# A change to a kernel

A Trainium2 kernel in Tile for eight cores. Each change is traced through the code before it is run; then its result is given, and at the end why.

## The inputs

From the reference program:

~~~python
kernel_name = 'mk_decoder_preln_d1_seqx_r4_0d1588'
~~~

The reference program's inputs, by name, type and shape, before any split over the cores:

~~~text
x: bfloat16 [4, 512, 256]
ctx_1024: bfloat16 [4, 512, 256]
fside_Bx1xSxS2_0: bfloat16 [4, 1, 512, 512]
L0_attn_Wq: bfloat16 [256, 256]
L0_attn_Wk: bfloat16 [256, 256]
L0_attn_Wv: bfloat16 [256, 256]
L0_attn_q_gamma: bfloat16 [16]
L0_attn_q_beta: bfloat16 [16]
L0_attn_k_gamma: bfloat16 [16]
L0_attn_k_beta: bfloat16 [16]
L0_attn_Wo: bfloat16 [256, 256]
L0_attn_bo: bfloat16 [256]
L0_xattn_Wq: bfloat16 [1024, 256]
L0_xattn_Wk: bfloat16 [1024, 256]
L0_xattn_Wv: bfloat16 [1024, 256]
L0_xattn_Wo: bfloat16 [256, 1024]
L0_ffn_gate_w: bfloat16 [256, 8]
L0_ffn_gate_up_w: bfloat16 [8, 256, 1024]
L0_ffn_down_w: bfloat16 [8, 512, 256]
~~~

## The kernel

This version passes the check below.

~~~python
import math
import numpy as np
import ml_dtypes
import concourse.bass as bass
import concourse.tile as tile
from concourse import mybir
from concourse.kernels.custom_comms.mesh import tile_mesh_allgather_device
F32 = mybir.dt.float32
BF = mybir.dt.bfloat16
U32 = mybir.dt.uint32
ALU = mybir.AluOpType
ACTF = mybir.ActivationFunctionType
AX = mybir.AxisListType
S, D, H, HD = 512, 256, 16, 16
EPS = 1e-5
SLOT_TILES = [[0, 3, 1, 2], [1, 2, 0, 3]]
def input_shard_spec():
    b = ("core_a", "core_b")
    return {
        "x": (b, None, None),
        "ctx_1024": (b, None, None),
        "fside_Bx1xSxS2_0": (b, None, None, None),
    }
def _host_tables():
    pos = np.arange(S, dtype=np.float32)[:, None]
    di = np.arange(0, HD, 2, dtype=np.float32) / HD
    theta = pos * np.exp(-di * math.log(10000.0)).astype(np.float32)
    cos = np.repeat(np.cos(theta), 2, axis=1)
    sin = np.repeat(np.sin(theta), 2, axis=1)
    sgn = np.concatenate([-np.ones(8), np.ones(8)]).astype(np.float32)[None, :]
    cs = np.stack([cos, sin * sgn], axis=1)
    t = np.zeros((2, 128, 4 * 2 * HD + 2), np.float32)
    for h in range(2):
        t[h, :, :128] = np.stack([cs[k * 128:(k + 1) * 128] for k in SLOT_TILES[h]], axis=1).reshape(128, 128)
    t[1, :, 128] = 1.0
    t[0, :, 129] = 1.0
    return t.reshape(256, -1)
def kernel(tc, ins, outs):
    nc = tc.nc
    V, A, G, T, SY = nc.vector, nc.scalar, nc.gpsimd, nc.tensor, nc.sync
    x_d = ins["x"][0]
    ctx_d = ins["ctx_1024"][0]
    mask_d = ins["fside_Bx1xSxS2_0"][0, 0]
    bf = ml_dtypes.bfloat16
    tab_c = nc.inline_tensor(_host_tables(), name="tab_c")
    chead = np.eye(128) - np.kron(np.eye(8), np.full((16, 16), 1 / 16.0))
    cst_c = nc.inline_tensor(np.concatenate([np.eye(128), chead, np.triu(np.ones((128, 128)))], 1).astype(bf), name="cst_c")
    iota_c = nc.inline_tensor(np.tile(np.arange(8, dtype=np.float32), (128, 1)), name="iota_c")
    A.preload_act_table_set("natural_log_exp_and_others")
    h = SY.partition_id() % 2
    offs = [h * 128, (3 - h) * 128, (1 - h) * 128, (2 + h) * 128]
    ha = A.partition_id() % 2
    offa = [ha * 128, (3 - ha) * 128, (1 - ha) * 128, (2 + ha) * 128]
    hg = G.partition_id() % 2
    offg = [hg * 128, (3 - hg) * 128, (1 - hg) * 128, (2 + hg) * 128]
    with tc.sbuf_pool(name="const", bufs=1) as cp, tc.sbuf_pool(name="work", bufs=2) as wp, \
            tc.psum_pool(name="ps", bufs=2) as pp:
        def ps_s():
            return pp.tile([128, 2, 512], F32, name="s")
        xs = cp.tile([128, 4, D], BF, name="xs")
        cst = cp.tile([128, 3, 128], BF, name="cst")
        wn = [cp.tile([128, 2, D], BF, name="wn%d" % i) for i in range(3)]
        tab = cp.tile([128, 130], F32, name="tab")
        gb = cp.tile([128, 4, HD], BF, name="gb")
        bo = cp.tile([128, D], BF, name="bo")
        iota = cp.tile([128, 8], F32, name="iota")
        gw = cp.tile([128, 2, 8], BF, name="gw")
        def load_w(eng, i, n):
            eng.dma_start(out=wn[i][:], in_=ins[n][:, :].rearrange("(t p) d -> p t d", p=128))
        def load_gb(eng, i, n):
            eng.dma_start(out=gb[:, i, :], in_=ins[n][:].unsqueeze(0).to_broadcast([128, HD]))
        SY.dma_start(out=xs[:, 0, :], in_=x_d[bass.ds(offs[0], 128), :])
        A.dma_start(out=cst[:].rearrange("p a b -> p (a b)"), in_=cst_c[:, :])
        load_w(G, 1, "L0_attn_Wv")
        load_w(SY, 0, "L0_attn_Wk")
        load_w(A, 2, "L0_attn_Wq")
        G.dma_start(out=xs[:, 2, :], in_=x_d[bass.ds(offg[2], 128), :])
        A.dma_start(out=tab[:], in_=tab_c[bass.ds(ha * 128, 128), :])
        load_gb(SY, 0, "L0_attn_k_gamma")
        load_gb(A, 2, "L0_attn_q_gamma")
        load_gb(SY, 1, "L0_attn_k_beta")
        load_gb(A, 3, "L0_attn_q_beta")
        A.dma_start(out=xs[:, 1, :], in_=x_d[bass.ds(offa[1], 128), :])
        G.dma_start(out=xs[:, 3, :], in_=x_d[bass.ds(offg[3], 128), :])
        G.dma_start(out=bo[:], in_=ins["L0_attn_bo"][:].unsqueeze(0).to_broadcast([128, D]))
        G.dma_start(out=iota[:], in_=iota_c[:, :])
        G.dma_start(out=gw[:], in_=ins["L0_ffn_gate_w"][:, :].rearrange("(k p) e -> p k e", p=128))
        def load_t(name, ap, rows, cols):
            t = cp.tile([128, cols // 128, rows], BF, name=name)
            SY.dma_start_transpose(out=t[:], in_=ap)
            return t
        ctxT = load_t("ctxT", ctx_d, S, D)
        xwkT = load_t("xwkT", ins["L0_xattn_Wk"][:, :], 1024, D)
        xwvT = load_t("xwvT", ins["L0_xattn_Wv"][:, :], 1024, D)
        mT = cp.tile([128, 4, 256], BF, name="mT")
        for s in range(2):
            SY.dma_start_transpose(out=mT[:, :, s * 128:(s + 1) * 128], in_=mask_d[bass.ds(offs[s], 128), :])
        woT = load_t("woT", ins["L0_attn_Wo"][:, :], D, D)
        xwqT = load_t("xwqT", ins["L0_xattn_Wq"][:, :], 1024, D)
        xwoT = load_t("xwoT", ins["L0_xattn_Wo"][:, :], D, 1024)
        wgu = cp.tile([128, 8, 2, 1024], BF, name="wgu")
        wdn = cp.tile([128, 8, 4, D], BF, name="wdn")
        for e in range(8):
            SY.dma_start(out=wgu[:, e], in_=ins["L0_ffn_gate_up_w"][e].rearrange("(k p) f -> p k f", p=128))
            SY.dma_start(out=wdn[:, e], in_=ins["L0_ffn_down_w"][e].rearrange("(k p) d -> p k d", p=128))
        ident, tri = cst[:, 0], cst[:, 2]
        wz = cp.tile([128, 512], BF, name="wz")
        V.memset(wz[:], 0.0)
        pw = pp.tile([128, 512], F32, name="o")
        for _ in range(14):
            T.matmul(pw[:], wz[:, 0:128], wz[:], start=True, stop=True)
        sel = tab[:, 128:130]
        wT = cp.tile([128, 2, 768], BF, name="wT")
        for kd in range(2):
            ps = ps_s()
            for i in range(3):
                for ot in range(2):
                    c = i * 256 + ot * 128
                    T.matmul(ps[:, c // 512, c % 512:c % 512 + 128], wn[i][:, ot, kd * 128:(kd + 1) * 128], cst[:, 0 if i == 1 else 1], start=True, stop=True)
            A.copy(out=wT[:, kd, :], in_=ps[:].rearrange("p a b -> p (a b)")[:, 0:768])
        rope = tab[:, 0:128].rearrange("p (s c i) -> p s c i", s=4, c=2)
        T1 = cp.tile([128, 4, 2, HD], BF, name="T1")
        T2 = cp.tile([128, 4, 2, HD], BF, name="T2")
        T3 = cp.tile([128, 4, 2, HD], F32, name="T3")
        T3b = cp.tile([128, 4, 2, HD], F32, name="T3b")
        T3p = cp.tile([128, 6, 4, 32], BF, name="T3p")
        T3T = cp.tile([128, 6, 128], BF, name="T3T")
        def rope_tables():
            G.memset(T3p[:], 0.0)
            cosv, sinv = rope[:, :, 0, :], rope[:, :, 1, :]
            for i in range(2):
                gam, bet = gb[:, 2 * i, :], gb[:, 2 * i + 1, :]
                b4 = [128, 4, HD]
                V.tensor_tensor(out=T1[:, :, i], in0=cosv, in1=gam.unsqueeze(1).to_broadcast(b4), op=ALU.mult)
                for half in range(2):
                    lo = slice(8 * half, 8 * half + 8)
                    gp = gam.rearrange("p (a two) -> p a two", two=2)[:, :, 1 - half].unsqueeze(1).to_broadcast([128, 4, 8])
                    bp = bet.rearrange("p (a two) -> p a two", two=2)[:, :, 1 - half].unsqueeze(1).to_broadcast([128, 4, 8])
                    V.tensor_tensor(out=T2[:, :, i, lo], in0=sinv[:, :, lo], in1=gp, op=ALU.mult)
                    V.tensor_tensor(out=T3b[:, :, i, lo], in0=sinv[:, :, lo], in1=bp, op=ALU.mult)
                V.tensor_tensor(out=T3[:, :, i], in0=cosv, in1=bet.unsqueeze(1).to_broadcast(b4), op=ALU.mult)
            V.tensor_tensor(out=T3[:], in0=T3[:], in1=T3b[:], op=ALU.add)
            V.tensor_copy(out=T3p[:, 0:4, :, 0:HD], in_=T3[:, :, 0].unsqueeze(2).to_broadcast([128, 4, 4, HD]))
            for dup in range(2):
                V.tensor_copy(out=T3p[:, 4:6, :, dup * HD:(dup + 1) * HD], in_=T3[:, 0:2, 1].unsqueeze(2).to_broadcast([128, 2, 4, HD]))
            pt = pp.tile([128, 8, 128], BF, name="t")
            for u in range(6):
                T.transpose(pt[:, u, :], T3p[:, u].rearrange("p j i -> p (j i)"), ident)
            A.copy(out=T3T[:], in_=pt[:, 0:6])
            yield
        kT = cp.tile([128, 4, 4, 128], BF, name="kT")
        qT = cp.tile([128, 4, 2, 128], BF, name="qT")
        vaug = cp.tile([128, 5, H, HD + 1], BF, name="vaug")
        G.memset(vaug[:, 0:3, :, HD:HD + 1], 1.0)
        G.tensor_copy(out=vaug[:, 3, :, HD], in_=sel[:, 1:2].to_broadcast([128, H]))
        G.tensor_copy(out=vaug[:, 4, :, HD], in_=sel[:, 0:1].to_broadcast([128, H]))
        xb = cp.tile([128, 2, D], F32, name="xb")
        last_k, last_ln = [None], [None]
        mhalf = cp.tile([128, 1], F32, name="mhalf")
        G.memset(mhalf[:], -0.5)
        def stats(src):
            st = wp.tile([128, 6], F32, name="st")
            mv = wp.tile([128, 2], F32, name="mv")
            rs = wp.tile([128, 2], F32, name="rs")
            V.bn_stats(out=st[:], in_=src)
            V.bn_aggr(out=mv[:], in_=st[:])
            V.tensor_scalar(out=rs[:, 1:2], in0=mv[:, 1:2], scalar1=EPS, scalar2=None, op0=ALU.add)
            G.tensor_tensor(out=rs[:, 0:1], in0=rs[:, 1:2], in1=mhalf[:], op=ALU.pow)
            return mv, rs
        def transpose_evac(dst, src, copy=V.tensor_copy):
            pt = pp.tile([128, 2, 128], BF, name="t")
            for k in range(2):
                T.transpose(pt[:, k, :], src[:, k * 128:(k + 1) * 128], ident)
            copy(out=dst, in_=pt[:])
        def phase_a(s):
            mv, rs = stats(xs[:, s, :])
            G.tensor_scalar(out=rs[:, 1:2], in0=mv[:, 1:2], scalar1=EPS, scalar2=EPS, op0=ALU.add, op1=ALU.mult)
            xc = wp.tile([128, D], BF, name="xc")
            V.tensor_scalar(out=xc[:], in0=xs[:, s, :], scalar1=mv[:, 0:1], scalar2=None, op0=ALU.subtract)
            xcT = wp.tile([128, 2, 128], BF, name="xcT")
            yield
            transpose_evac(xcT[:], xc, A.copy if s == 0 else V.tensor_copy)
            yield
            n = 2 if s < 2 else 1
            if n == 2:
                ps = ps_s()
            else:
                ps = pp.tile([128, 1, 512], F32, name="o")
            for k in range(2):
                T.matmul(ps[:, 0, :], xcT[:, k, :], wT[:, k, 0:512], start=(k == 0), stop=(k == 1))
            if n == 2:
                for k in range(2):
                    T.matmul(ps[:, 1, 0:256], xcT[:, k, :], wT[:, k, 512:768], start=(k == 0), stop=(k == 1))
            yield
            qk = ps[:, 0:n, 0:256].rearrange("p n (h i) -> p n h i", i=HD)
            sq = wp.tile([128, n, H, HD], BF, name="sq")
            A.activation(out=sq[:], in_=qk, func=ACTF.Square)
            ss = wp.tile([128, n, H], F32, name="ss")
            V.tensor_reduce(out=ss[:], in_=sq[:], axis=AX.X, op=ALU.add)
            yield
            A.activation(out=ss[:], in_=ss[:], func=ACTF.Ln, scale=1.0 / HD, bias=rs[:, 1:2])
            last_ln[0] = A.activation(out=ss[:], in_=ss[:], func=ACTF.Exp, scale=-0.5)
            vv = ps[:, 0, 256:512].rearrange("p (h i) -> p h i", i=HD)
            if s >= 2:
                rm = wp.tile([128, 1], F32, name="rm")
                G.tensor_tensor(out=rm[:], in0=rs[:, 0:1], in1=sel[:, s - 2:s - 1], op=ALU.mult)
                A.activation(out=vaug[:, 4 if s == 2 else 3, :, 0:HD], in_=vv, func=ACTF.Copy, scale=rm[:, 0:1])
            if s < 3:
                A.activation(out=vaug[:, s, :, 0:HD], in_=vv, func=ACTF.Copy, scale=rs[:, 0:1])
            yield
            qn = wp.tile([128, n, H, HD], BF, name="qn")
            V.tensor_tensor(out=qn[:], in0=qk, in1=ss[:].unsqueeze(3).to_broadcast([128, n, H, HD]), op=ALU.mult)
            kp = wp.tile([128, H, 32], BF, name="kp")
            qp = wp.tile([128, 2, H, HD], BF, name="qp")
            for i in range(n):
                d1 = kp[:, :, 0:HD] if i == 0 else qp[:, 0]
                V.tensor_tensor(out=d1, in0=qn[:, i], in1=T1[:, s, i].unsqueeze(1).to_broadcast([128, H, HD]), op=ALU.mult)
                for half in range(2):
                    lo = slice(8 * half, 8 * half + 8)
                    d2 = kp[:, :, HD + 8 * half:HD + 8 * half + 8] if i == 0 else qp[:, 1, :, lo]
                    V.tensor_tensor(
                        out=d2,
                        in0=qn[:, i].rearrange("p h (a two) -> p h a two", two=2)[:, :, :, 1 - half],
                        in1=T2[:, s, i, lo].unsqueeze(1).to_broadcast([128, H, 8]), op=ALU.mult)
                yield
            ptk = pp.tile([128, 4, 128], BF, name="t")
            for g in range(4):
                T.transpose(ptk[:, g, :], kp[:, 4 * g:4 * g + 4, :].rearrange("p j i -> p (j i)"), ident)
            V.tensor_tensor(out=kT[:, :, s, :], in0=ptk[:], in1=T3T[:, s].unsqueeze(1).to_broadcast([128, 4, 128]), op=ALU.add)
            if n == 2:
                yield
                qq = wp.tile([128, H, 2, HD], BF, name="qq")
                for dup in range(2):
                    V.tensor_tensor(out=qq[:, :, dup, :], in0=qp[:, 0], in1=qp[:, 1], op=ALU.add)
                yield
                ptq = pp.tile([128, 4, 128], BF, name="t")
                for g in range(4):
                    T.transpose(ptq[:, g, :], qq[:, 4 * g:4 * g + 4].rearrange("p j c i -> p (j c i)"), ident)
                V.tensor_tensor(out=qT[:, :, s, :], in0=ptq[:], in1=T3T[:, 4 + s].unsqueeze(1).to_broadcast([128, 4, 128]), op=ALU.add)
                G.tensor_tensor(out=xb[:, s], in0=xs[:, s, :], in1=bo[:], op=ALU.add)
        rz1 = cp.tile([128, 2, H], F32, name="rz1")
        rzx = cp.tile([128, 2, H], F32, name="rzx")
        BLOCKS = [[(0, 0, True), (2, 4, False)], [(0, 0, False), (1, 1, True), (2, 2, False), (3, 3, False)]]
        pos = [None, None]
        def pipelined(units, depth=1):
            queue = []
            for score, value in units:
                score()
                queue.append(value)
                if len(queue) > depth:
                    yield
                    queue.pop(0)()
                    yield
            for value in queue:
                value()
                yield
        def exp_mask():
            with tc.issue_after(last_k[0].ins):
                for s in range(2):
                    A.activation(out=em[:, s], in_=mT[:, :, s * 128:(s + 1) * 128], func=ACTF.Exp)
                    yield
        def self_attn(qs):
            blocks = BLOCKS[qs]
            nb = len(blocks)
            ng = 4 // nb
            po = pos[qs] = pp.tile([128, H, HD + 1], F32, name="o")
            def unit(gp, jp):
                pb = wp.tile([128, 2, ng, nb, 128], BF, name="pb%d" % qs, bufs=4)
                def score():
                    ps = ps_s()
                    pv = ps[:].rearrange("p j (g b q) -> p j g b q", g=ng, b=nb)
                    for gg in range(ng):
                        for b, (ks, vs, diag) in enumerate(blocks):
                            for jj in range(2):
                                r = 32 * (2 * jp + jj)
                                g = gp * ng + gg
                                T.matmul(pv[:, jj, gg, b, :], kT[r:r + 32, g, ks, :], qT[r:r + 32, g, qs, :], start=True, stop=True, tile_position=(r, 0))
                    A.activation(out=pb[:].rearrange("p j g b q -> p (j g b q)"), in_=ps[:].rearrange("p a b -> p (a b)"), func=ACTF.Exp, scale=0.25)
                    for b, (ks, vs, diag) in enumerate(blocks):
                        if diag:
                            w = pb[:, :, :, b, :].rearrange("p j g q -> p (j g) q") if ng > 1 else pb[:, :, 0, b, :]
                            V.tensor_tensor(out=w, in0=w, in1=tri.unsqueeze(1).to_broadcast([128, 2 * ng, 128]), op=ALU.mult)
                def value():
                    for jj in range(2):
                        for gg in range(ng):
                            hh = 4 * (gp * ng + gg) + 2 * jp + jj
                            for b, (ks, vs, diag) in enumerate(blocks):
                                first = gp == 0 and jp == 0 and jj == 0 and gg == 0 and b == 0
                                T.matmul(po[:, hh, :], pb[:, jj, gg, b, :], vaug[:, vs, hh, :], start=first, stop=(b == nb - 1), skip_group_check=True)
                return score, value
            yield from pipelined((unit(gp, jp) for gp in range(4 // ng) for jp in range(2)), depth=2)
        x1 = cp.tile([128, 2, D], F32, name="x1")
        qxT = cp.tile([128, 2, 8, 128], BF, name="qxT")
        def ln_T(src):
            mv, rs = stats(src)
            xn = wp.tile([128, D], BF, name="xn")
            V.tensor_scalar(out=xn[:], in0=src, scalar1=mv[:, 0:1], scalar2=rs[:, 0:1], op0=ALU.subtract, op1=ALU.mult)
            return xn
        def phase_c(s):
            po = pos[s]
            V.reciprocal(out=rz1[:, s], in_=po[:, :, HD])
            on = wp.tile([128, H, HD], BF, name="on")
            V.tensor_tensor(out=on[:], in0=po[:, :, 0:HD], in1=rz1[:, s].unsqueeze(2).to_broadcast([128, H, HD]), op=ALU.mult)
            yield
            onT = wp.tile([128, 2, 128], BF, name="onT")
            transpose_evac(onT[:], on[:].rearrange("p h i -> p (h i)"))
            yield
            py = pp.tile([128, D], F32, name="t")
            for k in range(2):
                T.matmul(py[:], onT[:, k, :], woT[:, k, :], start=(k == 0), stop=(k == 1))
            V.tensor_tensor(out=x1[:, s], in0=py[:], in1=xb[:, s], op=ALU.add)
            yield
            xn = ln_T(x1[:, s])
            yield
            xnT = wp.tile([128, 2, 128], BF, name="xnT")
            transpose_evac(xnT[:], xn)
            yield
            for hf in range(2):
                pq = pp.tile([128, 4, 128], F32, name="t")
                for et in range(4):
                    for k in range(2):
                        T.matmul(pq[:, et, :], xwqT[:, k, (4 * hf + et) * 128:(4 * hf + et + 1) * 128], xnT[:, k, :], start=(k == 0), stop=(k == 1))
                V.tensor_copy(out=qxT[:, s, 4 * hf:4 * hf + 4], in_=pq[:])
                yield
        em = cp.tile([128, 2, 4, 128], BF, name="em")
        kxT = cp.tile([128, 8, S], BF, name="kxT")
        vx = cp.tile([128, 4, H, 65], BF, name="vx")
        G.memset(vx[:, :, :, 64:65], 1.0)
        def cross_k():
            for ep in range(4):
                ps = ps_s()
                for e2 in range(2):
                    et = 2 * ep + e2
                    for k in range(2):
                        T.matmul(ps[:, e2, :], xwkT[:, k, et * 128:(et + 1) * 128], ctxT[:, k, :], start=(k == 0), stop=(k == 1))
                last_k[0] = A.copy(out=kxT[:, 2 * ep:2 * ep + 2, :], in_=ps[:])
                yield
        def cross_v():
            for kt in range(4):
                ps = ps_s()
                for hf in range(2):
                    for k in range(2):
                        T.matmul(ps[:, hf, :], ctxT[:, k, kt * 128:(kt + 1) * 128], xwvT[:, k, hf * 512:(hf + 1) * 512], start=(k == 0), stop=(k == 1))
                V.tensor_copy(out=vx[:, kt, :, 0:64], in_=ps[:].rearrange("p a (h i) -> p (a h) i", i=64))
                yield
        x2 = cp.tile([128, 2, D], F32, name="x2")
        last_exp, last_pool = [None], [None]
        def cross_attn(s):
            oT = wp.tile([128, 8, 128], BF, name="oT")
            pox = [None]
            def unit(hp):
                hq, h2 = hp // 2, hp % 2
                pb = wp.tile([128, 2, 4, 128], BF, name="pbx", bufs=4)
                def score():
                    ps = ps_s()
                    pv = ps[:].rearrange("p j (k q) -> p j k q", q=128)
                    for kt in range(4):
                        for jj in range(2):
                            r = 64 * jj
                            T.matmul(pv[:, jj, kt, :], kxT[r:r + 64, hp, kt * 128:(kt + 1) * 128], qxT[r:r + 64, s, hp, :], start=True, stop=True, tile_position=(r, 0))
                    last_exp[0] = A.activation(out=pb[:].rearrange("p j k q -> p (j k q)"), in_=ps[:].rearrange("p a b -> p (a b)"), func=ACTF.Exp)
                    if hp % 2:
                        V.tensor_tensor(out=pb[:, 0], in0=pb[:, 0], in1=em[:, s], op=ALU.mult)
                        last_pool[0] = G.tensor_tensor(out=pb[:, 1], in0=pb[:, 1], in1=em[:, s], op=ALU.mult)
                    else:
                        V.tensor_tensor(out=pb[:], in0=pb[:], in1=em[:, s].unsqueeze(1).to_broadcast([128, 2, 4, 128]), op=ALU.mult)
                def value():
                    if h2 == 0:
                        pox[0] = pp.tile([128, 512], F32, name="o")
                    po = pox[0][:, 0:260].rearrange("p (j i) -> p j i", i=65)
                    for jj in range(2):
                        for kt in range(4):
                            T.matmul(po[:, 2 * h2 + jj, :], pb[:, jj, kt, :], vx[:, kt, 2 * hp + jj, :], start=(h2 == 0 and jj == 0 and kt == 0), stop=(kt == 3), skip_group_check=True)
                    if h2 == 1:
                        rz = rzx[:, s, 4 * hq:4 * hq + 4]
                        V.reciprocal(out=rz, in_=po[:, :, 64])
                        on = wp.tile([128, 4, 64], BF, name="onx")
                        V.tensor_tensor(out=on[:], in0=po[:, :, 0:64], in1=rz.unsqueeze(2).to_broadcast([128, 4, 64]), op=ALU.mult)
                        late.append((hq, on, pox[0]))
                return score, value
            def drain_late():
                hq, on, bank = late.pop(0)
                pt = bank[:, 384:512].bitcast(BF).rearrange("p (k q) -> p k q", k=2)
                for k in range(2):
                    T.transpose(pt[:, k, :], on[:, 2 * k:2 * k + 2].rearrange("p j i -> p (j i)"), ident)
                V.tensor_copy(out=oT[:, 2 * hq:2 * hq + 2, :], in_=pt)
            late = []
            for k, _ in enumerate(pipelined((unit(hp) for hp in range(8)), depth=2)):
                if late:
                    drain_late()
                yield
            while late:
                drain_late()
                yield
            py = pp.tile([128, D], F32, name="t")
            for et in range(8):
                T.matmul(py[:], oT[:, et, :], xwoT[:, et, :], start=(et == 0), stop=(et == 7))
            V.tensor_tensor(out=x2[:, s], in0=py[:], in1=x1[:, s], op=ALU.add)
            yield
        gate = cp.tile([128, 2, 8], F32, name="gate")
        xnT3 = cp.tile([128, 2, 2, 128], BF, name="xnT3")
        yb = [cp.tile([128, D], BF, name="yb%d" % s) for s in range(2)]
        def phase_e(s):
            xn = ln_T(x2[:, s])
            yield
            transpose_evac(xnT3[:, s], xn)
            yield
        def router(s):
            pl = pp.tile([128, 8], F32, name="t")
            for k in range(2):
                T.matmul(pl[:], xnT3[:, s, k, :], gw[:, k, :], start=(k == 0), stop=(k == 1))
            lg = wp.tile([128, 8], F32, name="lg")
            V.tensor_copy(out=lg[:], in_=pl[:])
            mx = wp.tile([128, 8], F32, name="mx")
            ix = wp.tile([128, 8], U32, name="ix")
            V.max(out=mx[:], in_=lg[:])
            V.max_index(out=ix[:], in_max=mx[:], in_values=lg[:])
            ixf = wp.tile([128, 2], F32, name="ixf")
            V.tensor_copy(out=ixf[:], in_=ix[:, 0:2])
            w12 = wp.tile([128, 2], F32, name="w12")
            ee = wp.tile([128, 1], F32, name="ee")
            V.tensor_tensor(out=ee[:], in0=mx[:, 1:2], in1=mx[:, 0:1], op=ALU.subtract)
            A.activation(out=ee[:], in_=ee[:], func=ACTF.Tanh, scale=0.5)
            V.tensor_scalar(out=w12[:, 0:1], in0=ee[:], scalar1=-0.5, scalar2=0.5, op0=ALU.mult, op1=ALU.add)
            V.tensor_scalar(out=w12[:, 1:2], in0=ee[:], scalar1=0.5, scalar2=0.5, op0=ALU.mult, op1=ALU.add)
            ga = wp.tile([128, 2, 8], F32, name="ga")
            for i in range(2):
                V.tensor_scalar(out=ga[:, i], in0=iota[:], scalar1=ixf[:, i:i + 1], scalar2=w12[:, i:i + 1], op0=ALU.is_equal, op1=ALU.mult)
            V.tensor_tensor(out=gate[:, s], in0=ga[:, 0], in1=ga[:, 1], op=ALU.add)
            yield
        def experts(s):
            state = {}
            def unit(e):
                def up():
                    ps = ps_s()
                    pv = ps[:].rearrange("p u (f q) -> p u f q", q=128)
                    for u in range(2):
                        for f in range(4):
                            c0 = u * 512 + f * 128
                            for k in range(2):
                                T.matmul(pv[:, u, f, :], wgu[:, e, k, c0:c0 + 128], xnT3[:, s, k, :], start=(k == 0), stop=(k == 1))
                    sg = wp.tile([128, 512], BF, name="sg")
                    hT = state[e] = wp.tile([128, 512], BF, name="hT", bufs=3)
                    A.activation(out=sg[:], in_=ps[:, 0, :], func=ACTF.Silu)
                    V.tensor_tensor(out=hT[:], in0=sg[:], in1=ps[:, 1, :], op=ALU.mult)
                def down():
                    hT = state.pop(e)
                    pd = pp.tile([128, D], F32, name="o")
                    for f in range(4):
                        T.matmul(pd[:], hT[:, f * 128:(f + 1) * 128], wdn[:, e, f, :], start=(f == 0), stop=(f == 3))
                    dst = yb[s][:] if e == 7 else x2[:, s]
                    V.scalar_tensor_tensor(out=dst, in0=pd[:], scalar=gate[:, s, e:e + 1], in1=x2[:, s], op0=ALU.mult, op1=ALU.add)
                return up, down
            yield from pipelined((unit(e) for e in range(8)), depth=1)
        def gather(s):
            every = cp.tile([128, 8, D], BF, name="every%d" % s)
            tile_mesh_allgather_device(tc, every[:], yb[s][:], "R p f -> S p R f", replica_groups=[list(range(8))])
            for r in range(8):
                t = SLOT_TILES[r % 2][s]
                eng = SY if r % 2 else A
                eng.dma_start(out=outs[0][r // 2, t * 128:(t + 1) * 128, :], in_=every[:, r, :])
        def weave(*streams):
            live = [[g, rate, first, 0.0] for g, rate, first in streams]
            turn = 0
            while live:
                for x in list(live):
                    if turn >= x[2]:
                        x[3] += x[1]
                        while x[3] >= 1:
                            x[3] -= 1
                            if next(x[0], live) is live:
                                live.remove(x)
                                break
                turn += 1
        def chain(*gens):
            for g in gens:
                yield from g
        if True:
            weave((phase_a(0), 1, 0), (rope_tables(), 1, 2), (phase_a(2), 1, 1), (cross_k(), 0.5, 5), (phase_a(1), 1, 5), (phase_a(3), 1, 7))
            weave((self_attn(0), 1, 0), (cross_v(), 1, 0))
            weave((self_attn(1), 1, 0), (exp_mask(), 0.2, 0), (phase_c(0), 0.75, 0))
            weave((cross_attn(0), 1, 0), (phase_c(1), 1, 0))
            weave((cross_attn(1), 1, 0), (phase_e(0), 1, 0))
            with tc.issue_after(last_exp[0].ins):
                pre = A.preload_act_table_set("silu_and_others")
            with tc.issue_after(pre.ins):
                weave((chain(router(0), experts(0)), 1, 0), (chain(phase_e(1), router(1)), 1, 2))
                weave((experts(1), 1, 0))
        tc.hold_ready_signals([list(range(8))], last_pool[0].ins)
        with tc.issue_after(pre.ins):
            gather(0)
            gather(1)
~~~

## The check

Each version is built for the chip and then run in the instruction-level simulator with its race detector on. The run must end, and the outputs must be finite and agree with the reference within bounds. A version can fail by a data race, a semaphore race, a deadlock, NaN or inf, wrong values, a read of memory that it has not written, or a refusal by the build. The simulator fills memory that was never written with NaN and refuses most reads of bytes that still belong to an earlier tile. Tile gives a tile its slot at its first write; tiles of one tag take their slots in the order in which the code first writes them, while other ready work may be reordered; a deadlock over slots is found when the kernel is built.

## Change 1, to the kernel above

~~~diff
--- before.py
+++ after.py
@@ -75,13 +75,13 @@
         load_w(SY, 0, "L0_attn_Wk")
         load_w(A, 2, "L0_attn_Wq")
         G.dma_start(out=xs[:, 2, :], in_=x_d[bass.ds(offg[2], 128), :])
+        SY.dma_start(out=xs[:, 1, :], in_=x_d[bass.ds(offs[1], 128), :])
         A.dma_start(out=tab[:], in_=tab_c[bass.ds(ha * 128, 128), :])
+        G.dma_start(out=xs[:, 3, :], in_=x_d[bass.ds(offg[3], 128), :])
         load_gb(SY, 0, "L0_attn_k_gamma")
         load_gb(A, 2, "L0_attn_q_gamma")
         load_gb(SY, 1, "L0_attn_k_beta")
         load_gb(A, 3, "L0_attn_q_beta")
-        A.dma_start(out=xs[:, 1, :], in_=x_d[bass.ds(offa[1], 128), :])
-        G.dma_start(out=xs[:, 3, :], in_=x_d[bass.ds(offg[3], 128), :])
         G.dma_start(out=bo[:], in_=ins["L0_attn_bo"][:].unsqueeze(0).to_broadcast([128, D]))
         G.dma_start(out=iota[:], in_=iota_c[:, :])
         G.dma_start(out=gw[:], in_=ins["L0_ffn_gate_w"][:, :].rearrange("(k p) e -> p k e", p=128))
@@ -117,7 +117,7 @@
                 for ot in range(2):
                     c = i * 256 + ot * 128
                     T.matmul(ps[:, c // 512, c % 512:c % 512 + 128], wn[i][:, ot, kd * 128:(kd + 1) * 128], cst[:, 0 if i == 1 else 1], start=True, stop=True)
-            A.copy(out=wT[:, kd, :], in_=ps[:].rearrange("p a b -> p (a b)")[:, 0:768])
+            (V.tensor_copy if kd else A.copy)(out=wT[:, kd, :], in_=ps[:].rearrange("p a b -> p (a b)")[:, 0:768])
         rope = tab[:, 0:128].rearrange("p (s c i) -> p s c i", s=4, c=2)
         T1 = cp.tile([128, 4, 2, HD], BF, name="T1")
         T2 = cp.tile([128, 4, 2, HD], BF, name="T2")
@@ -126,23 +126,26 @@
         T3p = cp.tile([128, 6, 4, 32], BF, name="T3p")
         T3T = cp.tile([128, 6, 128], BF, name="T3T")
         def rope_tables():
-            G.memset(T3p[:], 0.0)
             cosv, sinv = rope[:, :, 0, :], rope[:, :, 1, :]
-            for i in range(2):
-                gam, bet = gb[:, 2 * i, :], gb[:, 2 * i + 1, :]
-                b4 = [128, 4, HD]
-                V.tensor_tensor(out=T1[:, :, i], in0=cosv, in1=gam.unsqueeze(1).to_broadcast(b4), op=ALU.mult)
+            b4 = [128, 4, HD]
+            def halves(out, eng, row):
                 for half in range(2):
                     lo = slice(8 * half, 8 * half + 8)
-                    gp = gam.rearrange("p (a two) -> p a two", two=2)[:, :, 1 - half].unsqueeze(1).to_broadcast([128, 4, 8])
-                    bp = bet.rearrange("p (a two) -> p a two", two=2)[:, :, 1 - half].unsqueeze(1).to_broadcast([128, 4, 8])
-                    V.tensor_tensor(out=T2[:, :, i, lo], in0=sinv[:, :, lo], in1=gp, op=ALU.mult)
-                    V.tensor_tensor(out=T3b[:, :, i, lo], in0=sinv[:, :, lo], in1=bp, op=ALU.mult)
-                V.tensor_tensor(out=T3[:, :, i], in0=cosv, in1=bet.unsqueeze(1).to_broadcast(b4), op=ALU.mult)
-            V.tensor_tensor(out=T3[:], in0=T3[:], in1=T3b[:], op=ALU.add)
-            V.tensor_copy(out=T3p[:, 0:4, :, 0:HD], in_=T3[:, :, 0].unsqueeze(2).to_broadcast([128, 4, 4, HD]))
+                    perm = row.rearrange("p (a two) -> p a two", two=2)[:, :, 1 - half].unsqueeze(1).to_broadcast([128, 4, 8])
+                    eng.tensor_tensor(out=out[:, :, lo], in0=sinv[:, :, lo], in1=perm, op=ALU.mult)
+            for i in range(2):
+                V.tensor_tensor(out=T1[:, :, i], in0=cosv, in1=gb[:, 2 * i, :].unsqueeze(1).to_broadcast(b4), op=ALU.mult)
+                halves(T2[:, :, i], V, gb[:, 2 * i, :])
+                yield
+            G.memset(T3p[:], 0.0)
+            for i in range(2):
+                halves(T3b[:, :, i], G, gb[:, 2 * i + 1, :])
+                G.tensor_tensor(out=T3[:, :, i], in0=cosv, in1=gb[:, 2 * i + 1, :].unsqueeze(1).to_broadcast(b4), op=ALU.mult)
+            G.tensor_tensor(out=T3[:], in0=T3[:], in1=T3b[:], op=ALU.add)
+            G.tensor_copy(out=T3p[:, 0:4, :, 0:HD], in_=T3[:, :, 0].unsqueeze(2).to_broadcast([128, 4, 4, HD]))
             for dup in range(2):
-                V.tensor_copy(out=T3p[:, 4:6, :, dup * HD:(dup + 1) * HD], in_=T3[:, 0:2, 1].unsqueeze(2).to_broadcast([128, 2, 4, HD]))
+                G.tensor_copy(out=T3p[:, 4:6, :, dup * HD:(dup + 1) * HD], in_=T3[:, 0:2, 1].unsqueeze(2).to_broadcast([128, 2, 4, HD]))
+            yield
             pt = pp.tile([128, 8, 128], BF, name="t")
             for u in range(6):
                 T.transpose(pt[:, u, :], T3p[:, u].rearrange("p j i -> p (j i)"), ident)
@@ -476,9 +479,9 @@
             for g in gens:
                 yield from g
         if True:
-            weave((phase_a(0), 1, 0), (rope_tables(), 1, 2), (phase_a(2), 1, 1), (cross_k(), 0.5, 5), (phase_a(1), 1, 5), (phase_a(3), 1, 7))
-            weave((self_attn(0), 1, 0), (cross_v(), 1, 0))
-            weave((self_attn(1), 1, 0), (exp_mask(), 0.2, 0), (phase_c(0), 0.75, 0))
+            weave((phase_a(0), 1, 0), (phase_a(2), 1, 1), (phase_a(1), 1, 3), (phase_a(3), 1, 4), (rope_tables(), 1, 2))
+            weave((self_attn(0), 1, 0), (cross_k(), 1, 0))
+            weave((self_attn(1), 1, 0), (exp_mask(), 0.2, 0), (cross_v(), 0.5, 2), (phase_c(0), 0.75, 0))
             weave((cross_attn(0), 1, 0), (phase_c(1), 1, 0))
             weave((cross_attn(1), 1, 0), (phase_e(0), 1, 0))
             with tc.issue_after(last_exp[0].ins):
~~~

### Trace

1. Hunks in order.
 - DMA hunk: `xs[:, 1, :]` moves from the A queue with `offa[1]` to SY with `offs[1]`; the `xs[:, 3, :]` load, still on G, is traced earlier.
 - `wT` hunk: trip kd=1 is evacuated by V, not A. It touches a two-bank tile of tag "s".
 - `rope_tables` hunk: T1 and T2 stay on V. T3b, T3 and T3p move to G. Yields are added.
 - weave hunk: `phase_a` starts become 0, 1, 3, 4 for s = 0, 2, 1, 3. Rope is listed last, starting at turn 2. `cross_k` moves beside `self_attn(0)`, and `cross_v` beside `self_attn(1)`.

2. DMA hunk. Does slot 1 still get the same rows? `offs[1]` is `(3 - h) * 128` with `h = SY.partition_id() % 2`, and `offa[1]` was `(3 - ha) * 128` from the same id read on A. For h=0 that is row 384, for h=1 row 256, which matches `SLOT_TILES`, [0,3,..] and [1,2,..]. The register behind `offs` belongs to SY, and SY issues the DMA. The four writes into `xs` cover disjoint slots and are all traced before `phase_a`. `offa` is left unused, but `ha` is still read by the `tab` load.

3. `wT` hunk. Trip kd=0 calls `A.copy` and kd=1 calls `V.tensor_copy`, both with `out=` and `in_=`. The columns written are c = 0, 128, ..., 640, so 0..767 are all filled: bank 0 fully, bank 1 columns 0..255. The read takes exactly 768 columns. V may read PSUM and write bf16 to SBUF; the narrow-write hazard is about PSUM destinations. The two copies use different "s" slots, hence different banks, and Tile orders each after its matmuls. Legal.

4. Rope operands on G. The operands are `tab` (F32), `gb` (BF), T3, T3b (F32) and T3p (BF), all in the SBUF pool `cp`. The Trainium skill's PSUM page bars GpSimd from PSUM; no operand here lies there. `halves` indexes `out[:, :, lo]` where `out` is `T2[:, :, i]` or `T3b[:, :, i]`, shape [128,4,16], so a slice of 8 gives [128,4,8], equal to `sinv[:, :, lo]` and to `perm`. The permutation is as before: half 0 takes odd elements, half 1 even ones. T2 receives gamma (row 2i) and T3b receives beta (row 2i+1). T3 receives cos times beta, and then T3b is added. Same formulas.

 T3p: the memset precedes the three copies on G. The skill's GPSIMD page warns that Pool instructions are not a barrier across Q7 cores, but every operation here is elementwise on its own partitions, and Tile supplies the waits. T3p rows 0..3 get columns 0:16 and keep zeros in 16:32; rows 4 and 5 get both halves. The layout is unchanged.

5. Is T1, T2 or T3T read in trace order before it is written? Every rate is 1, so one segment runs per turn. Rope starts at turn 2: turn 2 writes T1/T2 for i=0, turn 3 for i=1, turn 4 does the G work, and turn 5 does the transposes and `A.copy(out=T3T...)`.
 - `phase_a(0)`: segment 6 (the i=0 rotation) is turn 5, segment 7 is turn 6, and segment 8 (kT, reads T3T) is turn 7.
 - `phase_a(2)`: starts at 1, reads T1/T2 at turn 6 and T3T at turn 7.
 - `phase_a(1)`: segment 6 at turn 8, kT at turn 10, qT at turn 12.
 - `phase_a(3)`: segment 6 at turn 9, kT at turn 10.

 The earliest T1/T2 read is turn 5 against writes at 2 and 3. The earliest T3T read is turn 7 against a write at 5. Rope being last within its turn does not matter, because no margin is zero.

6. Slots of two-buffer tags with the tighter starts. Tag "rs": first writes in order s = 0 (turn 0), 2 (turn 1), 1 (turn 3), 3 (turn 4). The last reads of rs(0) are in segment 5 of `phase_a(0)`, turn 4 (`bias=rs[:, 1:2]`, `scale=rs[:, 0:1]`). So rs(1) is traced at turn 3 while rs(0) is still to be read at turn 4. Does this close a cycle? Releasing rs(0) needs ss(0), sq(0) and ps(0), which are first in their tags (ps(0) third in "s", behind the two `wT` tiles). None needs anything of `phase_a(1)`. Other ready work may pass the waiting `V.tensor_scalar`, so segment 5 proceeds and the slot comes free. rs(3) waits for rs(2), last read by segment 5 of `phase_a(2)` at turn 5. That needs the second "o" tile, rm(2) and ss(2), none behind rs(1) or rs(3). There is no cycle.

7. Remaining tags.
 - mv: last read within segment 1.
 - xcT: first writes at turns 1, 2, 4, 5, last reads at 2, 3.
 - sq: writer and reader share a segment.
 - ss: written at 3, 4, 6, 7; last reads at 5, 6 for the first two.
 - qn: 5, 6, 8, 9, with qn(0) read to turn 6 and qn(2) used in its own segment.
 - kp: 5, 6, 8, 9, with kp(0) and kp(2) both read at 7.

 PSUM "s" holds the two `wT` tiles, then `phase_a(0)` and `phase_a(1)`. "o" holds pw, `phase_a(2)` and `phase_a(3)`; the third takes pw's slot, and pw has no reader to wait for. "t": order is P0, P2, P1, P3 input transposes, rope, then the kp and qq transposes. Could rope's tile wait on P3 while P3 waits on rope? P3's transpose needs only xc(3), which reads mv(3) and not rs(3), and its evacuation needs xcT slots freed by segment 3 matmuls. It does not touch rope's outputs. All drain in order.

8. Moved `cross_k`. `exp_mask` evaluates `last_k[0].ins` at its first `next`, in the third weave. `cross_k` runs its four trips in the second weave, which ends only when its list is empty, so `last_k[0]` is set rather than None. While that generator is suspended inside the `with`, A instructions of `self_attn(1)` also go behind the last `kxT` copy. That copy needs `ctxT`, `xwkT` and earlier "s" slots, all traced before; its tile precedes every third-weave "s" tile, so the edge points backwards only. `kxT` is first read in `cross_attn(0)`, the fourth weave.

9. Moved `cross_v`. At rate 0.5 from turn 2 it takes all four kt trips before the third weave returns, because the weave runs until every stream ends. `vx` columns 0:64 come from V and column 64 from the earlier G memset; the first read is in the value units of `cross_attn(0)`. Its "s" tiles are each filled and evacuated in one trip and hold nothing across a yield. "o" in these weaves still carries only pos[0] and pos[1]; `phase_c(0)` and `phase_c(1)` free them where they did.

10. Weighing. The riskiest new access is the third `rs` tile, first written in the trace before the last read of the first; it closes on `A.activation(... scale=rs[:, 0:1])` of `phase_a(0)` depending on nothing in `phase_a(1)`. Next is T3T, closed by rope's copy at turn 5 before the read at turn 7. No fault was found; the forecast is a pass, with residual doubt over slot scheduling.

Verdict before the run: it passes the check (chance of passing: 88 in 100).

### Result

The version passed the check.

## Why change 1 passed

A near version read memory that it had not written, or went out of bounds:

~~~text
concourse.bass_interp.WorkerFailure: Worker process crashed during simulation: 1 (exit code 1), 2 (exit code 1), 3 (exit code 1), 4 (exit code 1), 5 (exit code 1), 6 (exit code 1), 7 (exit code 1), 8 (exit code 1)
Worker 1 raised RuntimeError: Attempt to read data for sbuf tensor T1_203 (id: 27) accessed memory that's uninitialized
(The other workers' errors are in this exception's `raised`, and on stderr.)
~~~

From that version to this one:

~~~diff
--- before.py
+++ after.py
@@ -127,21 +127,24 @@
         T3T = cp.tile([128, 6, 128], BF, name="T3T")
         def rope_tables():
-            G.memset(T3p[:], 0.0)
             cosv, sinv = rope[:, :, 0, :], rope[:, :, 1, :]
-            for i in range(2):
-                gam, bet = gb[:, 2 * i, :], gb[:, 2 * i + 1, :]
-                b4 = [128, 4, HD]
-                V.tensor_tensor(out=T1[:, :, i], in0=cosv, in1=gam.unsqueeze(1).to_broadcast(b4), op=ALU.mult)
+            b4 = [128, 4, HD]
+            def halves(out, eng, row):
                 for half in range(2):
                     lo = slice(8 * half, 8 * half + 8)
-                    gp = gam.rearrange("p (a two) -> p a two", two=2)[:, :, 1 - half].unsqueeze(1).to_broadcast([128, 4, 8])
-                    bp = bet.rearrange("p (a two) -> p a two", two=2)[:, :, 1 - half].unsqueeze(1).to_broadcast([128, 4, 8])
-                    V.tensor_tensor(out=T2[:, :, i, lo], in0=sinv[:, :, lo], in1=gp, op=ALU.mult)
-                    V.tensor_tensor(out=T3b[:, :, i, lo], in0=sinv[:, :, lo], in1=bp, op=ALU.mult)
-                V.tensor_tensor(out=T3[:, :, i], in0=cosv, in1=bet.unsqueeze(1).to_broadcast(b4), op=ALU.mult)
-            V.tensor_tensor(out=T3[:], in0=T3[:], in1=T3b[:], op=ALU.add)
-            V.tensor_copy(out=T3p[:, 0:4, :, 0:HD], in_=T3[:, :, 0].unsqueeze(2).to_broadcast([128, 4, 4, HD]))
+                    perm = row.rearrange("p (a two) -> p a two", two=2)[:, :, 1 - half].unsqueeze(1).to_broadcast([128, 4, 8])
+                    eng.tensor_tensor(out=out[:, :, lo], in0=sinv[:, :, lo], in1=perm, op=ALU.mult)
+            for i in range(2):
+                V.tensor_tensor(out=T1[:, :, i], in0=cosv, in1=gb[:, 2 * i, :].unsqueeze(1).to_broadcast(b4), op=ALU.mult)
+                halves(T2[:, :, i], V, gb[:, 2 * i, :])
+                yield
+            G.memset(T3p[:], 0.0)
+            for i in range(2):
+                halves(T3b[:, :, i], G, gb[:, 2 * i + 1, :])
+                G.tensor_tensor(out=T3[:, :, i], in0=cosv, in1=gb[:, 2 * i + 1, :].unsqueeze(1).to_broadcast(b4), op=ALU.mult)
+            G.tensor_tensor(out=T3[:], in0=T3[:], in1=T3b[:], op=ALU.add)
+            G.tensor_copy(out=T3p[:, 0:4, :, 0:HD], in_=T3[:, :, 0].unsqueeze(2).to_broadcast([128, 4, 4, HD]))
             for dup in range(2):
-                V.tensor_copy(out=T3p[:, 4:6, :, dup * HD:(dup + 1) * HD], in_=T3[:, 0:2, 1].unsqueeze(2).to_broadcast([128, 2, 4, HD]))
+                G.tensor_copy(out=T3p[:, 4:6, :, dup * HD:(dup + 1) * HD], in_=T3[:, 0:2, 1].unsqueeze(2).to_broadcast([128, 2, 4, HD]))
+            yield
             pt = pp.tile([128, 8, 128], BF, name="t")
             for u in range(6):
@@ -477,5 +480,5 @@
                 yield from g
         if True:
-            weave((phase_a(0), 1, 0), (phase_a(2), 1, 1), (phase_a(1), 1, 3), (phase_a(3), 1, 4), (rope_tables(), 1, 5))
+            weave((phase_a(0), 1, 0), (phase_a(2), 1, 1), (phase_a(1), 1, 3), (phase_a(3), 1, 4), (rope_tables(), 1, 2))
             weave((self_attn(0), 1, 0), (cross_k(), 1, 0))
             weave((self_attn(1), 1, 0), (exp_mask(), 0.2, 0), (cross_v(), 0.5, 2), (phase_c(0), 0.75, 0))
~~~

The weak point is the first read of `T1`. Tile orders accesses as the code traces them, so a read traced before its write gets no wait on that write.

`phase_a(0)` starts at turn 0 and runs one segment a turn. Its sixth segment, `in1=T1[:, s, i]` with i=0, is traced at turn 5.

In the near version the tail of the weave is `(rope_tables(), 1, 5)`. That stream is listed last, so at turn 5 `phase_a(0)` runs first and reads `T1` with no writer traced. The message names tensor `T1_203` as uninitialized. It does not name the reading instruction, but the code leaves only one: this is the only `T1` read traced ahead of the `T1` writes, since the next stream to reach its sixth segment is `phase_a(2)`, at turn 6.

Here the entry is `(rope_tables(), 1, 2)`. The split generator writes `T1` and `T2` for i=0 at turn 2 and for i=1 at turn 3, does the Pool work at turn 4, and fills `T3T` at turn 5. Reads come at turn 5 (i=0), turn 6 (i=1) and turn 7 (`T3T`). The start value 2 is what closes the fault; the split in `rope_tables` also changed, and by the code alone a start of 5 would leave it open either way. The rule comes from the code's trace order and the message.

On a chip. No chip run of this version is shown, and a pass in the simulator leaves that open.

The trace in hindsight. Step 5 decided it: its turn table for rope (2, 3, 4, 5) and for the first reads (5 for T1, 7 for T3T) recounts correctly. Step 10 ranked `rs` and then `T3T` as riskiest, while the near version broke at `T1`, whose margin step 5 had already counted. The run settles the doubt over slots: the third and fourth `rs` tiles, traced at turns 3 and 4 before the last reads at turns 4 and 5, built without deadlock. It also settles, for the simulator, the moved `cross_k` and `cross_v`. No deciding line was left out.

To carry over. When generator streams are re-timed in a weave, count for each shared table the turn in which the part that is read is written and the turn of its first read, and on equal turns the order in the list, since Tile makes dependencies only from accesses already traced.
